# A change to a kernel

A Trainium2 kernel in raw Bass. Each change is traced through the code before it is run; then its result is given, and at the end why.

## The inputs

From the reference program:

~~~python
kernel_name = 'mk_dlrm_tower_d1_rec_r8_1d3df1'
~~~

The reference program's inputs, by name, type and shape:

~~~text
dense_ctx: float32 [1024, 16]
ids: int32 [1024, 39]
tbl_0: float32 [125000, 16]
tbl_1: float32 [125000, 16]
tbl_2: float32 [1000, 16]
tbl_3: float32 [1250, 16]
tbl_4: float32 [12500, 16]
tbl_5: float32 [1250, 16]
tbl_6: float32 [12500, 16]
tbl_7: float32 [12500, 16]
tbl_8: float32 [125000, 16]
tbl_9: float32 [125000, 16]
tbl_10: float32 [1000, 16]
tbl_11: float32 [125000, 16]
tbl_12: float32 [125000, 16]
tbl_13: float32 [1000, 16]
tbl_14: float32 [1250, 16]
tbl_15: float32 [125000, 16]
tbl_16: float32 [1000, 16]
tbl_17: float32 [1250, 16]
tbl_18: float32 [12500, 16]
tbl_19: float32 [12500, 16]
tbl_20: float32 [12500, 16]
tbl_21: float32 [1250, 16]
tbl_22: float32 [1250, 16]
tbl_23: float32 [1250, 16]
tbl_24: float32 [1250, 16]
tbl_25: float32 [12500, 16]
tbl_26: float32 [12500, 16]
tbl_27: float32 [12500, 16]
tbl_28: float32 [12500, 16]
tbl_29: float32 [1250, 16]
tbl_30: float32 [1000, 16]
tbl_31: float32 [1250, 16]
tbl_32: float32 [12500, 16]
tbl_33: float32 [1250, 16]
tbl_34: float32 [12500, 16]
tbl_35: float32 [1250, 16]
tbl_36: float32 [12500, 16]
tbl_37: float32 [12500, 16]
tbl_38: float32 [1000, 16]
W_top1: float32 [400, 512]
b_top1: float32 [512]
W_top2: float32 [512, 256]
b_top2: float32 [256]
W_top3: float32 [256, 1]
L0_rec_f0: float32 [1521, 128]
L0_rec_f1: float32 [4992, 128]
L0_rec_f2: float32 [4992, 128]
~~~

## The kernel

This version passes the check below. Parts that the changes do not touch are left out, as marked.

~~~python
import numpy as np
import concourse.bass as bass
from concourse import mybir
from concourse.alu_op_type import AluOpType as ALU
from contextlib import ExitStack
FP32 = mybir.dt.float32
F32R = mybir.dt.float32r
INT32 = mybir.dt.int32
ACT = mybir.ActivationFunctionType
AX = mybir.AxisListType
P = 128
B, F, D, M, DENSE = 1024, 39, 16, 128, 16
H1, H2 = 512, 256
GROUPS = B // P
TILES = D
TQ = 4
QUADS = TILES // TQ
COLS = TQ * P
ROT = F // 2 + 1
RPC = 3
CHUNKS = -(-ROT // RPC)
FPB = 4
BANKS = -(-F // FPB)
RING = 4
SLOTS = TILES * BANKS
ACT_BANKS = ((1, 4, 6, 9), (1, 4, 6, 9))
BLK = 8
NBLK = P // BLK
NARR = 8
FX = F + 1
ALL_QUADS = GROUPS * QUADS
HALF = D // 2
XW = RPC * F + 1
def bank_features(u):
    return range(FPB * u, min(F, FPB * u + FPB))
def features_of(act, i, u=BANKS):
    return sum(len(bank_features(k)) for k in range(u) if (k in ACT_BANKS[i % 2]) == act)
def features_before(act, i, u=0):
    return sum(features_of(act, k) for k in range(i)) + (features_of(act, i, u) if u else 0)
NA, ND = features_before(True, TILES), features_before(False, TILES)
SUMS = max(features_of(True, i) for i in range(2)) + 2
def halvings(n):
    steps, left = [], []
    while n > 1:
        steps.append((0, n // 2, n // 2))
        if n % 2:
            left.append(n - 1)
        n //= 2
    while len(left) > 1:
        steps.append((0, left.pop(), 1))
    return steps if left else steps[:-1], (left or [1])[0]
def steps_before(i):
    return sum(len(halvings(features_of(True, k) + 2)[0]) for k in range(i))
QSLOTS = TQ * BANKS
T_AT, XT_AT = -16, -14
Z_AT = [-4 + 4 * c for c in range(CHUNKS)]
HI_AT = [at + 2 for at in Z_AT]
LO_AT = [at + 3 for at in Z_AT]
L0_AT = [at + 9 for at in Z_AT]
X1H_AT, X1L_AT, S0_AT = L0_AT[-1] + 1, L0_AT[-1] + 2, L0_AT[-1] + 4
DT_SLOT = 18
P2_SLOT = [27 + 4 * t for t in range(NBLK)]
S2_SLOT, S2_PER_SLOT = 114, 2
MLP1_SLOT, MLP2_SLOT, MLP3_SLOT = 140, 148, 154
S0_COPY_SLOT = 149
XP0_AT = [XT_AT - QSLOTS + 1 + k for k in range(QUADS - 1)]
XP_SLOT = [94 + 4 * q for q in range(QUADS)]
GATHER_LAST, GATHER_FROM = 8, 11
GATHER_TILES = GATHER_LAST + TILES - GATHER_FROM
def rows_of(c):
    return F * min(RPC, ROT - RPC * c)
def slabs_of(c):
    return min(RPC, ROT - RPC * c)
def build(nc, ids, dense, tables, w0, w1, w2, wt1, bt1, wt2, bt2, wt3, c_ident, c_sel, c_mask, y):
    ctx = ExitStack()
    with ctx:
        def sb(name, shape, dt=FP32):
            return ctx.enter_context(nc.sbuf_tensor(name, shape, dt))
        def pb(name, shape):
            return ctx.enter_context(nc.psum_tensor(name, shape, FP32))
        def sem(name):
            return ctx.enter_context(nc.semaphore(name))
        ident = sb("ident", [P, P])
# ... lines 84 to 93 left out
        ids_all = sb("ids_all", [P, GROUPS, F], INT32)
        xg = sb("xg", [P, F * D])
        xp = sb("xp", [P, 2, D, XW])
        xt = sb("xt", [2 * F, COLS])
        x_rot = sb("x_rot", [RPC * F, CHUNKS, COLS])
        z_hi = sb("z_hi", [RPC * F, 2, COLS], F32R)
        z_lo = sb("z_lo", [RPC * F, 2, COLS], F32R)
        x1_hi = sb("x1_hi", [M, 2, COLS], F32R)
        x1_lo = sb("x1_lo", [M, 2, COLS], F32R)
# ... lines 103 to 106 left out
        p2 = sb("p2", [M, FX, P])
        s0_acc = sb("s0_acc", [M, P])
        s0_quad = sb("s0_quad", [M, P])
        s0_in = sb("s0_in", [M, P])
        s2_in = sb("s2_in", [M, P])
        dense_sb = sb("dense_sb", [P, DENSE])
        dense_t = sb("dense_t", [P, P])
        h1 = sb("h1", [P, H1 // P, P])
        h2 = sb("h2", [P, H2 // P, P])
        y_sb = sb("y_sb", [1, P])
        w1_stage = p2[:, 0:F, :].rearrange("g f m -> g (f m)")
        z0 = parts[0:RPC * F].rearrange("p a s m -> p (a s m)")[:, 0:CHUNKS * COLS].rearrange("p (c n) -> p c n", n=COLS)
        va, vb, vs = x2[0:RPC * F, 0:CHUNKS, :], x2[0:RPC * F, CHUNKS:2 * CHUNKS, :], x2r[0:RPC * F, 0:CHUNKS, :]
        w0_twice = nc.dram_tensor("w0_twice", (2, F, 2 * F, M), FP32).ap()
        xt_rows = nc.dram_tensor("xt_rows", (2 * F, COLS), FP32).ap()
        x0_rows = nc.dram_tensor("x0_rows", (P, D, FX), FP32).ap()
        u_ps = [pb(f"u_ps{i}", [P, FPB * M]) for i in range(RING)]
        a_ps = pb("a_ps", [P, COLS])
        z_ps = pb("z_ps", [P, COLS])
        x1_ps = pb("x1_ps", [M, COLS])
        post_ps = pb("post_ps", [P, 512])
# ... lines 128 to 135 left out
        dense_in = sem("dense_in")
        gathered = sem("gathered")
        x0_rows_in = sem("x0_rows_in")
        blk_in = sem("blk_in")
        rot_in = [sem(f"rot_in{c}") for c in range(CHUNKS)]
        x2r_in0 = [sem("x2r_in0")]
        x2r_in1 = [sem(f"x2r_in1_{n}") for n in range(NARR)]
        y_out = sem("y_out")
        xt_rows_in = sem("xt_rows_in")
        zeroed = sem("zeroed")
        blk_zeroed = sem("blk_zeroed")
        v_prep = sem("v_prep")
# ... lines 148 to 150 left out
        w1_bank_ready = sem("w1_bank_ready")
        w1_lo_ready = sem("w1_lo_ready")
        xp_ready = sem("xp_ready")
        xt_ready = sem("xt_ready")
        xt_copied = sem("xt_copied")
        z_ready = sem("z_ready")
        z_hi_ready = sem("z_hi_ready")
        z_lo_ready = sem("z_lo_ready")
        l0_done = sem("l0_done")
        x1_hi_ready = sem("x1_hi_ready")
        x1_lo_ready = sem("x1_lo_ready")
        s0_reduced = sem("s0_reduced")
        s0_added = sem("s0_added")
        s0_in_ready = sem("s0_in_ready")
        u_ready = sem("u_ready")
# ... lines 166 to 168 left out
        x2_ready = sem("x2_ready")
        p2_ready = sem("p2_ready")
        p2_copied = sem("p2_copied")
        s2_ready = sem("s2_ready")
        s2_copied = sem("s2_copied")
        dt_ready = sem("dt_ready")
# ... lines 175 to 178 left out
        h2_copied = sem("h2_copied")
        y_ready = sem("y_ready")
        y_copied = sem("y_copied")
        block = ctx.enter_context(nc.Block())
        def reach(eng, s, value):
            if value > 0:
                eng.wait_ge(s, value)
        def due(j, s, at):
            if (s - at) % QSLOTS:
                return None
            m = (s - at) // QSLOTS + 1
            n = j * QUADS + m
            if m < 0 or n >= ALL_QUADS:
                return None
            return n, m % QUADS, j + m // QUADS
        def chunk_due(j, s, ats):
            for c, at in enumerate(ats):
                if due(j, s, at):
                    return (c, *due(j, s, at))
            return None
        def before_group0():
            return range(min(T_AT, Z_AT[0]) - QSLOTS, 0)
        def by_vector(j, i):
            return j == GROUPS - 1 and i == TILES - 1
        def add_up(eng, j, i):
            s = parts[:, i % 2]
            eng.wait_ge(act_part, j * NA + features_before(True, i + 1))
            eng.wait_ge(dve_part, j * ND + features_before(False, i + 1))
            steps, left = halvings(features_of(True, i) + 2)
            done = j * steps_before(TILES) + steps_before(i)
            for n, (to, of, count) in enumerate(steps):
                if n:
                    eng.wait_ge(add_step, done + n)
                eng.tensor_tensor(s[:, to:to + count], s[:, to:to + count], s[:, of:of + count],
                                  ALU.add).then_inc(add_step, 1)
            eng.wait_ge(add_step, done + len(steps))
            if i == 0:
                reach(eng, x2r_in0[0], j * NBLK * 16)
            if i == TILES // 2:
                for arrived in x2r_in1:
                    reach(eng, arrived, j * NBLK // NARR * 16)
            eng.tensor_tensor(x2[:, i, :], s[:, 0, :], s[:, left, :], ALU.add).then_inc(x2_ready, 1)
        @block.sync
        def _(sp):
# ... lines 223 to 243 left out
                sp.dma_start(wt3_sb[:], wt3.rearrange("(k p) n -> p (k n)", p=P)).then_inc(mlp_in, 16)
                sp.dma_start(bt1_sb[:], bt1.rearrange("(k p) -> p k", p=P)).then_inc(mlp_in, 16)
                sp.dma_start(bt2_sb[:], bt2.rearrange("(k p) -> p k", p=P)).then_inc(mlp_in, 16)
            def rotate(n):
                sp.wait_ge(xt_copied, n + 1)
                reach(sp, z_ready, CHUNKS * n)
                sp.dma_start(xt_rows, xt[:]).then_inc(xt_rows_in, 16)
                sp.wait_ge(xt_rows_in, 16 * (n + 1))
                for c in range(CHUNKS):
                    stretches = bass.AP(tensor=xt_rows.tensor, offset=xt_rows.offset + RPC * c * COLS,
                                        ap=[[COLS, slabs_of(c)], [COLS, F], [1, COLS]])
                    sp.dma_start(x_rot[0:rows_of(c), c, :], stretches).then_inc(rot_in[c], 16)
            def regroup(half, arrived):
                rows = BLK * HALF
                for t in range(NBLK):
                    sp.dma_start(x2r[half * rows:(half + 1) * rows, t, :],
                                 x2[BLK * t:BLK * (t + 1), half * HALF:(half + 1) * HALF, :]
                                 ).then_inc(arrived[t * len(arrived) // NBLK], 16)
            def blocks(g):
                sp.wait_ge(xp_ready, QUADS * (g + 1))
                reach(sp, blk_in, BLK * 2 * 16 * g)
                sp.dma_start(x0_rows, xp[:, g % 2, :, XW - FX:XW]).then_inc(x0_rows_in, 16)
                sp.wait_ge(x0_rows_in, 16 * (g + 1))
                reach(sp, p2_ready, NBLK * g)
                for half in range(2):
                    for b in range(BLK):
                        row = (half * BLK + b) * HALF
                        sp.dma_start(blk[row:row + HALF, :, FX * b:FX * (b + 1)],
                                     x0_rows.rearrange("(t b) d f -> b d t f", b=BLK)[b, half * HALF:(half + 1) * HALF]
                                     ).then_inc(blk_in, 16)
            def store_y(g):
                sp.wait_ge(y_copied, g + 1)
                sp.dma_start(y[bass.ts(g, P), :].rearrange("b n -> n b"), y_sb[:]).then_inc(y_out, 16)
            def last_half(g):
                sp.wait_ge(x2_ready, (g + 1) * TILES)
                reach(sp, p2_ready, NBLK * g)
                regroup(1, x2r_in1)
            rotate(0)
            rotate(1)
            sp.wait_ge(blk_zeroed, 1)
            for j in range(GROUPS):
                if j > 0:
                    last_half(j - 1)
                if j > 1:
                    store_y(j - 2)
                if QUADS * j + 2 < ALL_QUADS:
                    rotate(QUADS * j + 2)
                reach(sp, dt_ready, j)
                sp.dma_start(dense_sb[:], dense[bass.ts(j, P), :]).then_inc(dense_in, 16)
                rotate(QUADS * j + 3)
                sp.wait_ge(x2_ready, j * TILES + TILES // 2)
                reach(sp, p2_ready, NBLK * j)
                regroup(0, x2r_in0)
                blocks(j)
                for m in (4, 5):
                    if QUADS * j + m < ALL_QUADS:
                        rotate(QUADS * j + m)
            last_half(GROUPS - 1)
            store_y(GROUPS - 2)
            store_y(GROUPS - 1)
            sp.wait_ge(y_out, 16 * GROUPS)
        @block.gpsimd
        def _(pool):
            def gathers(g, first, last):
                if first == 0:
                    reach(pool, xp_ready, QUADS * g)
                for f in range(first, last):
                    pool.indirect_dma_start(xg[:, D * f:D * (f + 1)], None, tables[f],
                                            bass.IndirectOffsetOnAxis(ap=ids_all[:, g, f:f + 1], axis=0)).then_inc(gathered, 16)
            def spread(n):
                return min(F, -(-F * n // GATHER_TILES))
            pool.wait_ge(ids0_in, 16)
            gathers(0, 0, F)
            pool.wait_ge(ids_in, 16)
            gathers(1, 0, spread(TILES - GATHER_FROM))
            pool.wait_ge(v_prep, CHUNKS + 2)
            for j in range(GROUPS):
                for i in range(TILES):
                    if i < GATHER_LAST and j + 1 < GROUPS:
                        n = i + TILES - GATHER_FROM
                        gathers(j + 1, spread(n), spread(n + 1))
                    if i >= GATHER_FROM and j + 2 < GROUPS:
                        n = i - GATHER_FROM
                        gathers(j + 2, spread(n), spread(n + 1))
                    if not by_vector(j, i):
                        add_up(pool, j, i)
        @block.tensor
        def _(pe):
            def transpose_x0(n, q, g):
                pe.wait_ge(xp_ready, n + 1)
                reach(pe, z_ready, CHUNKS * n)
                for r in range(TQ):
                    last = pe.transpose(a_ps[0:RPC * F, r * P:(r + 1) * P],
                                        xp[:, g % 2, q * TQ + r, 0:RPC * F], ident[:])
                last.then_inc(xt_ready, 1)
            def layer0(n, q, c):
                if c == 0:
                    reach(pe, x1_hi_ready, n)
                    reach(pe, x1_lo_ready, n)
                    reach(pe, s0_reduced, n)
                rows, k = rows_of(c), (CHUNKS * q + c) % 2
                if n == 0:
                    pe.wait_ge(z_ready, c + 1)
                    pe.matmul(x1_ps[:], vs[0:rows, c, :], z0[0:rows, c, :],
                              start=(c == 0), stop=(c == CHUNKS - 1)).then_inc(l0_done, 1)
                    return
                pe.wait_ge(z_hi_ready, CHUNKS * (n - 1) + c + 1)
                pe.wait_ge(z_lo_ready, CHUNKS * (n - 1) + c + 1)
                terms = ((v_hi, z_hi), (v_lo, z_hi), (v_hi, z_lo))
                for i, (v, zz) in enumerate(terms):
                    last = pe.matmul(x1_ps[:], v[0:rows, c, :], zz[0:rows, k, :],
                                     start=(c == 0 and i == 0), stop=(c == CHUNKS - 1 and i == 2))
                last.then_inc(l0_done, 1)
            def layer1(j, i, u):
# ... lines 358 to 375 left out
                for k, (x1, w) in enumerate(terms):
                    last = pe.matmul(out, x1[:, q % 2, r * P:(r + 1) * P], w[:, cols], start=(k == 0), stop=(k == 2))
                last.then_inc(u_ready, 1)
            def post(g, s, banks=(post_ps,)):
                if s == DT_SLOT:
                    pe.wait_ge(dense_in, 16 * (g + 1))
                    pe.matmul(post_ps[0:DENSE, 384:512], dense_sb[:], ident[:], start=True, stop=True).then_inc(dt_ready, 1)
                if s in P2_SLOT:
                    t = P2_SLOT.index(s)
                    if t == 0:
                        pe.wait_ge(x2r_in0[0], NBLK * 16 * (g + 1))
                        pe.wait_ge(blk_in, BLK * 2 * 16 * (g + 1))
                        pe.wait_ge(dt_copied, g + 1)
# ... lines 389 to 392 left out
                    pe.matmul(banks[t % len(banks)][:, 0:BLK * FX], x2r[:, t, :], blk[:, t, :],
                              start=True, stop=True).then_inc(p2_ready, 1)
                first = (s - S2_SLOT) * S2_PER_SLOT
                if 0 <= first < F:
                    if first == 0:
                        pe.wait_ge(p2_copied, NBLK * (g + 1))
                    for f in range(first, min(F, first + S2_PER_SLOT)):
                        last = pe.matmul(post_ps[:, 0:P], w2_sb[:, f, :], p2[:, f, :], start=(f == 0), stop=(f == F - 1))
                    if f == F - 1:
                        last.then_inc(s2_ready, 1)
                if MLP1_SLOT <= s < MLP1_SLOT + H1 // P:
                    n = s - MLP1_SLOT
# ... lines 405 to 420 left out
                if s == MLP3_SLOT:
                    pe.wait_ge(h2_copied, (g + 1) * (H2 // P))
                    for k in range(H2 // P):
                        last = pe.matmul(post_ps[0:1, 0:P], wt3_sb[:, k:k + 1], h2[:, k, :],
                                         start=(k == 0), stop=(k == H2 // P - 1))
                    last.then_inc(y_ready, 1)
            def ahead(j, s):
                if due(j, s, T_AT):
                    transpose_x0(*due(j, s, T_AT))
                if chunk_due(j, s, L0_AT):
                    c, n, q, _ = chunk_due(j, s, L0_AT)
                    layer0(n, q, c)
            pe.wait_ge(ident_in, 16)
            pe.wait_ge(v_prep, CHUNKS + 2)
            for s in before_group0():
                ahead(0, s)
            pe.wait_ge(v_hi_ready, 1)
            pe.wait_ge(v_lo_ready, 1)
            pe.wait_ge(w1_hi_ready, BANKS)
            pe.wait_ge(w1_lo_ready, BANKS)
            pe.wait_ge(w2_in, 16)
            pe.wait_ge(mlp_in, 16 * 6)
# ... lines 443 to 453 left out
        @block.scalar
        def _(act):
            act.dma_start(w1_stage, w1.rearrange("(f g) m -> g f m", g=M)).then_inc(w1_in, 16)
            def permute_x0(g, q):
                act.wait_ge(gathered, 16 * F * (g + 1))
                reach(act, xt_ready, QUADS * (g - 1))
                reach(act, dve_part, ND * (g - 1))
                reach(act, act_part, NA * (g - 1))
                reach(act, x0_rows_in, 16 * (g - 1))
                act.activation(xp[:, g % 2, TQ * q:TQ * (q + 1), 0:RPC * F].rearrange("p d (r f) -> p d r f", f=F),
                               xg[:].rearrange("p (f d) -> p d f", d=D)[:, TQ * q:TQ * (q + 1), :].unsqueeze(2).broadcast_to([P, TQ, RPC, F]),
                               ACT.Copy).then_inc(xp_ready, 1)
            def ahead(j, s):
                if due(j, s, XT_AT):
                    n, q, _ = due(j, s, XT_AT)
                    act.wait_ge(xt_ready, n + 1)
                    reach(act, xt_rows_in, 16 * n)
                    act.activation(xt[:], a_ps[0:2 * F, :], ACT.Copy).then_inc(xt_copied, 1)
                if chunk_due(j, s, HI_AT) and chunk_due(j, s, HI_AT)[1] > 0:
                    c, n, q, _ = chunk_due(j, s, HI_AT)
                    rows, k = rows_of(c), (CHUNKS * q + c) % 2
                    act.wait_ge(z_ready, CHUNKS * n + c + 1)
                    reach(act, l0_done, CHUNKS * n + c - 1)
                    act.activation(z_hi[0:rows, k, :], z_ps[0:rows, :], ACT.Copy).then_inc(z_hi_ready, 1)
                if due(j, s, X1H_AT):
                    n, q, _ = due(j, s, X1H_AT)
                    act.wait_ge(l0_done, CHUNKS * (n + 1))
                    reach(act, u_ready, QSLOTS * (n - 1))
                    act.activation(x1_hi[:, q % 2, :], x1_ps[:], ACT.Copy).then_inc(x1_hi_ready, 1)
            def post(g, s, banks=(post_ps,)):
                if s == DT_SLOT + 1:
                    act.wait_ge(dt_ready, g + 1)
                    act.activation(dense_t[0:DENSE, :], post_ps[0:DENSE, 384:512], ACT.Copy).then_inc(dt_copied, 1)
                for t in range(NBLK):
                    if s == P2_SLOT[t] + 1:
                        act.wait_ge(p2_ready, NBLK * g + t + 1)
                        act.activation(p2[:, :, BLK * t:BLK * (t + 1)],
                                       banks[t % len(banks)][:, 0:BLK * FX].rearrange("p (b f) -> p f b", f=FX),
                                       ACT.Copy).then_inc(p2_copied, 1)
                if s == S2_SLOT + F // S2_PER_SLOT + 1:
                    act.wait_ge(s2_ready, g + 1)
                    act.activation(s2_in[:], post_ps[:, 0:P], ACT.Copy).then_inc(s2_copied, 1)
                if s == MLP1_SLOT + H1 // P:
                    act.wait_ge(h1_ready, g + 1)
                    for n in range(H1 // P):
                        act.activation(h1[:, n, :], post_ps[:, n * P:(n + 1) * P], ACT.Relu,
                                       bias=bt1_sb[:, n:n + 1]).then_inc(h1_copied, 1)
                if s == MLP2_SLOT + H2 // P:
                    act.wait_ge(h2_ready, g + 1)
                    for n in range(H2 // P):
                        act.activation(h2[:, n, :], post_ps[:, n * P:(n + 1) * P], ACT.Relu,
                                       bias=bt2_sb[:, n:n + 1]).then_inc(h2_copied, 1)
                if s == MLP3_SLOT + 1:
                    act.wait_ge(y_ready, g + 1)
                    reach(act, y_out, 16 * g)
                    act.activation(y_sb[:], post_ps[0:1, 0:P], ACT.Copy).then_inc(y_copied, 1)
# ... lines 510 to 517 left out
            for c in range(CHUNKS):
                last = act.activation(v_hi[0:rows_of(c), c, :], vs[0:rows_of(c), c, :], ACT.Copy)
            last.then_inc(v_hi_ready, 1)
            permute_x0(0, 0)
            for s in before_group0():
                ahead(0, s)
                if s in XP0_AT:
                    permute_x0(0, XP0_AT.index(s) + 1)
            act.wait_ge(w1_lo_ready, BANKS)
            act.wait_ge(mlp_in, 16 * 6)
            for j in range(GROUPS):
                act.wait_ge(xp_ready, QUADS * (j + 1))
                for s in range(SLOTS):
                    i, u = divmod(s, BANKS)
                    if u in ACT_BANKS[i % 2]:
# ... lines 533 to 535 left out
                        for k, f in enumerate(bank_features(u)):
                            act.activation(parts[:, i % 2, features_of(True, i, u) + k, :],
                                           u_ps[s % RING][:, k * M:(k + 1) * M], ACT.Copy,
                                           scale=xp[:, j % 2, i, f:f + 1]).then_inc(act_part, 1)
                    if s in XP_SLOT and j + 1 < GROUPS:
                        permute_x0(j + 1, XP_SLOT.index(s))
                    ahead(j, s)
                    if j > 0:
                        post(j - 1, s)
            for s in range(SLOTS):
                post(GROUPS - 1, s, (post_ps, *u_ps[0:3]))
        @block.vector
        def _(dve):
            def ahead(j, s):
                if chunk_due(j, s, LO_AT) and chunk_due(j, s, LO_AT)[1] > 0:
                    c, n, q, _ = chunk_due(j, s, LO_AT)
                    rows, k = rows_of(c), (CHUNKS * q + c) % 2
                    dve.wait_ge(z_hi_ready, CHUNKS * (n - 1) + c + 1)
                    reach(dve, l0_done, CHUNKS * n + c - 1)
                    dve.tensor_tensor(z_lo[0:rows, k, :], z_ps[0:rows, :], z_hi[0:rows, k, :].bitcast(FP32),
                                      ALU.subtract).then_inc(z_lo_ready, 1)
                if chunk_due(j, s, Z_AT):
                    c, n, q, _ = chunk_due(j, s, Z_AT)
                    rows = rows_of(c)
                    if c == 0:
                        dve.wait_ge(xt_copied, n + 1)
                    dve.wait_ge(rot_in[c], 16 * (n + 1))
                    reach(dve, z_lo_ready, CHUNKS * (n - 1) + c)
                    dve.tensor_tensor(z0[0:rows, c, :] if n == 0 else z_ps[0:rows, :], a_ps[0:rows, :], x_rot[0:rows, c, :],
                                      ALU.mult).then_inc(z_ready, 1)
                if due(j, s, X1L_AT):
                    n, q, _ = due(j, s, X1L_AT)
                    dve.wait_ge(x1_hi_ready, n + 1)
                    reach(dve, u_ready, QSLOTS * (n - 1))
                    dve.tensor_tensor(x1_lo[:, q % 2, :], x1_ps[:], x1_hi[:, q % 2, :].bitcast(FP32),
                                      ALU.subtract).then_inc(x1_lo_ready, 1)
                if due(j, s, S0_AT):
                    n, q, g = due(j, s, S0_AT)
                    reach(dve, s0_added, n)
                    if q == 0:
                        reach(dve, s0_in_ready, g)
                    dve.tensor_reduce(s0_acc[:] if q == 0 else s0_quad[:], x1_ps[:].rearrange("m (d b) -> m b d", b=P),
                                      AX.X, ALU.add).then_inc(s0_reduced, 1)
                    dve.wait_ge(s0_reduced, n + 1)
                    if q == 0:
                        dve.nop().then_inc(s0_added, 1)
                    else:
                        dve.tensor_tensor(s0_acc[:], s0_acc[:], s0_quad[:], ALU.add).then_inc(s0_added, 1)
            dve.memset(xp[:, :, :, XW - 1:XW], 1.0).then_inc(zeroed, 1)
            dve.memset(dense_t[:], 0.0).then_inc(zeroed, 1)
            dve.memset(wt1_sb[:, 3, :], 0.0).then_inc(zeroed, 1)
# ... lines 587 to 600 left out
            for c in range(CHUNKS):
                last = dve.tensor_tensor(v_lo[0:rows_of(c), c, :], vs[0:rows_of(c), c, :],
                                         v_hi[0:rows_of(c), c, :].bitcast(FP32), ALU.subtract)
            last.then_inc(v_lo_ready, 1)
            for s in before_group0():
                ahead(0, s)
            for j in range(GROUPS):
                dve.wait_ge(xp_ready, QUADS * (j + 1))
                for s in range(SLOTS):
                    i, u = divmod(s, BANKS)
                    if u not in ACT_BANKS[i % 2]:
# ... lines 612 to 639 left out
def kernel(**inputs):
# ... lines 641 to 644 left out
    def given(name, a):
        a = np.ascontiguousarray(a)
        arrays[name] = a
        return nc.dram_tensor(name, a.shape, mybir.dt.from_np(a.dtype), kind="ExternalInput").ap()
    ids = given("ids", inputs["ids"])
    dense = given("dense_ctx", inputs["dense_ctx"])
# ... lines 651 to 657 left out
    y = nc.dram_tensor("y", (B, 1), FP32, kind="ExternalOutput").ap()
# ... lines 659 to 662 left out
~~~

## The check

Each version is built for the chip and then run in the instruction-level simulator with its race detector on. The run must end, and the outputs must be finite and agree with the reference within bounds. A version can fail by a data race, a semaphore race, a deadlock, NaN or inf, wrong values, a read of memory that it has not written, or a refusal by the build. The simulator fills memory that was never written with NaN and refuses most reads of bytes that still belong to an earlier tile.

## Change 1, to the kernel above

~~~diff
--- before.py
+++ after.py
@@ -27,6 +27,7 @@
 BLK = 8
 NBLK = P // BLK
 NARR = 8
+XR_ACT, XR_DVE = (2, 4, 6), (0, 1, 3, 5)
 FX = F + 1
 ALL_QUADS = GROUPS * QUADS
 HALF = D // 2
@@ -52,20 +53,21 @@
 def steps_before(i):
     return sum(len(halvings(features_of(True, k) + 2)[0]) for k in range(i))
 QSLOTS = TQ * BANKS
-T_AT, XT_AT = -16, -14
+A_AT = -10
 Z_AT = [-4 + 4 * c for c in range(CHUNKS)]
-HI_AT = [at + 2 for at in Z_AT]
-LO_AT = [at + 3 for at in Z_AT]
-L0_AT = [at + 9 for at in Z_AT]
-X1H_AT, X1L_AT, S0_AT = L0_AT[-1] + 1, L0_AT[-1] + 2, L0_AT[-1] + 4
+Z1_AT = [5 + 3 * c for c in range(CHUNKS)]
+HI, LO, L0 = 2, 3, 9
+X1H_AT, X1L_AT, S0_AT = Z_AT[-1] + L0 + 1, Z_AT[-1] + L0 + 2, Z_AT[-1] + L0 + 4
 DT_SLOT = 18
 P2_SLOT = [27 + 4 * t for t in range(NBLK)]
 S2_SLOT, S2_PER_SLOT = 114, 2
 MLP1_SLOT, MLP2_SLOT, MLP3_SLOT = 140, 148, 154
 S0_COPY_SLOT = 149
-XP0_AT = [XT_AT - QSLOTS + 1 + k for k in range(QUADS - 1)]
-XP_SLOT = [94 + 4 * q for q in range(QUADS)]
-GATHER_LAST, GATHER_FROM = 8, 11
+XP_SLOT = [82 + 4 * q for q in range(QUADS)]
+XP_T_SLOT = (93, 99, 158, SLOTS + 2)
+XT_AFTER = 2
+LAST_HALF_SLOT, Y_SLOT, DENSE_SLOT, HALF_SLOT, BLOCKS_SLOT = 11, 15, 16, 96, 112
+GATHER_LAST, GATHER_FROM = 7, 10
 GATHER_TILES = GATHER_LAST + TILES - GATHER_FROM
 def rows_of(c):
     return F * min(RPC, ROT - RPC * c)
@@ -94,7 +96,7 @@
         ids_all = sb("ids_all", [P, GROUPS, F], INT32)
         xg = sb("xg", [P, F * D])
         xp = sb("xp", [P, 2, D, XW])
-        xt = sb("xt", [2 * F, COLS])
+        xt = sb("xt", [RPC * F, 2, COLS])
         x_rot = sb("x_rot", [RPC * F, CHUNKS, COLS])
         z_hi = sb("z_hi", [RPC * F, 2, COLS], F32R)
         z_lo = sb("z_lo", [RPC * F, 2, COLS], F32R)
@@ -111,14 +113,14 @@
         s2_in = sb("s2_in", [M, P])
         dense_sb = sb("dense_sb", [P, DENSE])
         dense_t = sb("dense_t", [P, P])
-        h1 = sb("h1", [P, H1 // P, P])
-        h2 = sb("h2", [P, H2 // P, P])
+        h1, h2 = p2[:, 0:H1 // P, :], p2[:, H1 // P:H1 // P + H2 // P, :]
         y_sb = sb("y_sb", [1, P])
         w1_stage = p2[:, 0:F, :].rearrange("g f m -> g (f m)")
         z0 = parts[0:RPC * F].rearrange("p a s m -> p (a s m)")[:, 0:CHUNKS * COLS].rearrange("p (c n) -> p c n", n=COLS)
+        xr = p2[:].rearrange("g f m -> g (f m)")[:, 0:CHUNKS * TQ * RPC * F].rearrange("g (c d p) -> g c d p", c=CHUNKS, d=TQ)
         va, vb, vs = x2[0:RPC * F, 0:CHUNKS, :], x2[0:RPC * F, CHUNKS:2 * CHUNKS, :], x2r[0:RPC * F, 0:CHUNKS, :]
         w0_twice = nc.dram_tensor("w0_twice", (2, F, 2 * F, M), FP32).ap()
-        xt_rows = nc.dram_tensor("xt_rows", (2 * F, COLS), FP32).ap()
+        xt_rows = nc.dram_tensor("xt_rows", (2 * QUADS, 2 * F, COLS), FP32).ap()
         x0_rows = nc.dram_tensor("x0_rows", (P, D, FX), FP32).ap()
         u_ps = [pb(f"u_ps{i}", [P, FPB * M]) for i in range(RING)]
         a_ps = pb("a_ps", [P, COLS])
@@ -151,6 +153,11 @@
         w1_bank_ready = sem("w1_bank_ready")
         w1_lo_ready = sem("w1_lo_ready")
         xp_ready = sem("xp_ready")
+        xp0_ready = sem("xp0_ready")
+        xr_act = sem("xr_act")
+        xr_dve = sem("xr_dve")
+        rot0_ready = sem("rot0_ready")
+        a_ready = sem("a_ready")
         xt_ready = sem("xt_ready")
         xt_copied = sem("xt_copied")
         z_ready = sem("z_ready")
@@ -179,27 +186,44 @@
         h2_copied = sem("h2_copied")
         y_ready = sem("y_ready")
         y_copied = sem("y_copied")
+        first_banks = (*u_ps, z_ps)
         block = ctx.enter_context(nc.Block())
         def reach(eng, s, value):
             if value > 0:
                 eng.wait_ge(s, value)
-        def due(j, s, at):
-            if (s - at) % QSLOTS:
-                return None
-            m = (s - at) // QSLOTS + 1
-            n = j * QUADS + m
-            if m < 0 or n >= ALL_QUADS:
-                return None
-            return n, m % QUADS, j + m // QUADS
-        def chunk_due(j, s, ats):
-            for c, at in enumerate(ats):
-                if due(j, s, at):
-                    return (c, *due(j, s, at))
+        def due(j, s, at, at1=None):
+            for m in range(QUADS + 2):
+                n = j * QUADS + m
+                slot = (m - 1) * QSLOTS + (at1 if n == 1 and at1 is not None else at)
+                if s == slot and 0 < n < ALL_QUADS:
+                    return n, m % QUADS, j + m // QUADS
             return None
-        def before_group0():
-            return range(min(T_AT, Z_AT[0]) - QSLOTS, 0)
+        def chunk_due(j, s, later):
+            for c in range(CHUNKS):
+                if due(j, s, Z_AT[c] + later, Z1_AT[c] + later):
+                    return (c, *due(j, s, Z_AT[c] + later, Z1_AT[c] + later))
+            return None
+        def next_x0(j, s, later):
+            for q, slot in enumerate(XP_T_SLOT):
+                g = j + 1 - (slot + later) // SLOTS
+                if s == (slot + later) % SLOTS and g < GROUPS and QUADS * g + q >= QUADS - 1:
+                    return QUADS * g + q
+            return None
+        def xp_is_ready(eng, g, quads=QUADS):
+            eng.wait_ge(xp_ready, 1 + QUADS * (g - 1) + quads if g else 1)
+            if g == 0 and quads > 1:
+                eng.wait_ge(xp0_ready, quads - 1)
         def by_vector(j, i):
             return j == GROUPS - 1 and i == TILES - 1
+        def permute_x0(copy, g, q):
+            return copy(xp[:, g % 2, TQ * q:TQ * (q + 1), 0:RPC * F].rearrange("p d (r f) -> p d r f", f=F),
+                        xg[:].rearrange("p (f d) -> p d f", d=D)[:, TQ * q:TQ * (q + 1), :].unsqueeze(2)
+                        .broadcast_to([P, TQ, RPC, F]))
+        def rotate_x0(copy, c):
+            first = xp[:, 0, 0:TQ, RPC * c:RPC * c + F]
+            stretches = bass.AP(tensor=first.tensor, offset=first.offset,
+                                ap=[first.ap[0], first.ap[1], [1, slabs_of(c)], first.ap[2]])
+            return copy(xr[:, c, :, 0:rows_of(c)].rearrange("p d (k f) -> p d k f", f=F), stretches)
         def add_up(eng, j, i):
             s = parts[:, i % 2]
             eng.wait_ge(act_part, j * NA + features_before(True, i + 1))
@@ -244,15 +268,18 @@
                 sp.dma_start(wt3_sb[:], wt3.rearrange("(k p) n -> p (k n)", p=P)).then_inc(mlp_in, 16)
                 sp.dma_start(bt1_sb[:], bt1.rearrange("(k p) -> p k", p=P)).then_inc(mlp_in, 16)
                 sp.dma_start(bt2_sb[:], bt2.rearrange("(k p) -> p k", p=P)).then_inc(mlp_in, 16)
-            def rotate(n):
+            def store_xt(n):
                 sp.wait_ge(xt_copied, n + 1)
-                reach(sp, z_ready, CHUNKS * n)
-                sp.dma_start(xt_rows, xt[:]).then_inc(xt_rows_in, 16)
-                sp.wait_ge(xt_rows_in, 16 * (n + 1))
-                for c in range(CHUNKS):
-                    stretches = bass.AP(tensor=xt_rows.tensor, offset=xt_rows.offset + RPC * c * COLS,
-                                        ap=[[COLS, slabs_of(c)], [COLS, F], [1, COLS]])
-                    sp.dma_start(x_rot[0:rows_of(c), c, :], stretches).then_inc(rot_in[c], 16)
+                reach(sp, z_ready, CHUNKS * (n - 2 * QUADS + 1))
+                sp.dma_start(xt_rows[n % (2 * QUADS)], xt[0:2 * F, n % 2, :]).then_inc(xt_rows_in, 16)
+            def rotate(n, c):
+                sp.wait_ge(xt_rows_in, 16 * n)
+                if n > 1:
+                    sp.wait_ge(z_ready, CHUNKS * (n - 1) + c + 1)
+                rows = xt_rows[n % (2 * QUADS)]
+                stretches = bass.AP(tensor=rows.tensor, offset=rows.offset + RPC * c * COLS,
+                                    ap=[[COLS, slabs_of(c)], [COLS, F], [1, COLS]])
+                sp.dma_start(x_rot[0:rows_of(c), c, :], stretches).then_inc(rot_in[c], 16)
             def regroup(half, arrived):
                 rows = BLK * HALF
                 for t in range(NBLK):
@@ -260,7 +287,7 @@
                                  x2[BLK * t:BLK * (t + 1), half * HALF:(half + 1) * HALF, :]
                                  ).then_inc(arrived[t * len(arrived) // NBLK], 16)
             def blocks(g):
-                sp.wait_ge(xp_ready, QUADS * (g + 1))
+                xp_is_ready(sp, g)
                 reach(sp, blk_in, BLK * 2 * 16 * g)
                 sp.dma_start(x0_rows, xp[:, g % 2, :, XW - FX:XW]).then_inc(x0_rows_in, 16)
                 sp.wait_ge(x0_rows_in, 16 * (g + 1))
@@ -278,26 +305,32 @@
                 sp.wait_ge(x2_ready, (g + 1) * TILES)
                 reach(sp, p2_ready, NBLK * g)
                 regroup(1, x2r_in1)
-            rotate(0)
-            rotate(1)
+            store_xt(1)
+            for c in range(CHUNKS):
+                rotate(1, c)
+            store_xt(2)
             sp.wait_ge(blk_zeroed, 1)
             for j in range(GROUPS):
-                if j > 0:
-                    last_half(j - 1)
-                if j > 1:
-                    store_y(j - 2)
-                if QUADS * j + 2 < ALL_QUADS:
-                    rotate(QUADS * j + 2)
-                reach(sp, dt_ready, j)
-                sp.dma_start(dense_sb[:], dense[bass.ts(j, P), :]).then_inc(dense_in, 16)
-                rotate(QUADS * j + 3)
-                sp.wait_ge(x2_ready, j * TILES + TILES // 2)
-                reach(sp, p2_ready, NBLK * j)
-                regroup(0, x2r_in0)
-                blocks(j)
-                for m in (4, 5):
-                    if QUADS * j + m < ALL_QUADS:
-                        rotate(QUADS * j + m)
+                for s in range(SLOTS):
+                    if s == LAST_HALF_SLOT and j > 0:
+                        last_half(j - 1)
+                    if s == Y_SLOT and j > 1:
+                        store_y(j - 2)
+                    if s == DENSE_SLOT:
+                        reach(sp, dt_ready, j)
+                        sp.dma_start(dense_sb[:], dense[bass.ts(j, P), :]).then_inc(dense_in, 16)
+                    if s == HALF_SLOT:
+                        sp.wait_ge(x2_ready, j * TILES + TILES // 2)
+                        reach(sp, p2_ready, NBLK * j)
+                        regroup(0, x2r_in0)
+                    if s == BLOCKS_SLOT:
+                        blocks(j)
+                    if next_x0(j, s, XT_AFTER):
+                        store_xt(next_x0(j, s, XT_AFTER))
+                    if chunk_due(j, s, 0):
+                        c, n, q, _ = chunk_due(j, s, 0)
+                        if n + 1 < ALL_QUADS:
+                            rotate(n + 1, c)
             last_half(GROUPS - 1)
             store_y(GROUPS - 2)
             store_y(GROUPS - 1)
@@ -305,8 +338,8 @@
         @block.gpsimd
         def _(pool):
             def gathers(g, first, last):
-                if first == 0:
-                    reach(pool, xp_ready, QUADS * g)
+                if first == 0 and g > 0:
+                    xp_is_ready(pool, g - 1)
                 for f in range(first, last):
                     pool.indirect_dma_start(xg[:, D * f:D * (f + 1)], None, tables[f],
                                             bass.IndirectOffsetOnAxis(ap=ids_all[:, g, f:f + 1], axis=0)).then_inc(gathered, 16)
@@ -314,6 +347,9 @@
                 return min(F, -(-F * n // GATHER_TILES))
             pool.wait_ge(ids0_in, 16)
             gathers(0, 0, F)
+            pool.wait_ge(gathered, 16 * F)
+            for q in range(1, QUADS):
+                permute_x0(pool.tensor_copy, 0, q).then_inc(xp0_ready, 1)
             pool.wait_ge(ids_in, 16)
             gathers(1, 0, spread(TILES - GATHER_FROM))
             pool.wait_ge(v_prep, CHUNKS + 2)
@@ -329,13 +365,30 @@
                         add_up(pool, j, i)
         @block.tensor
         def _(pe):
-            def transpose_x0(n, q, g):
-                pe.wait_ge(xp_ready, n + 1)
-                reach(pe, z_ready, CHUNKS * n)
+            def transpose_x0(n):
+                g, q = divmod(n, QUADS)
+                xp_is_ready(pe, g, q + 1)
+                if n > 1:
+                    pe.wait_ge(xt_copied, n)
+                if q == 0:
+                    reach(pe, p2_copied, NBLK * (g - 1))
+                if q > 1:
+                    reach(pe, y_copied, g - 1)
+                out = post_ps if n else a_ps
                 for r in range(TQ):
-                    last = pe.transpose(a_ps[0:RPC * F, r * P:(r + 1) * P],
-                                        xp[:, g % 2, q * TQ + r, 0:RPC * F], ident[:])
+                    last = pe.transpose(out[0:RPC * F, r * P:(r + 1) * P], xp[:, g % 2, q * TQ + r, 0:RPC * F], ident[:])
                 last.then_inc(xt_ready, 1)
+            def transpose_rotated(c):
+                if c in XR_ACT:
+                    pe.wait_ge(xr_act, XR_ACT.index(c) + 1)
+                else:
+                    pe.wait_ge(xr_dve, XR_DVE.index(c) + 1)
+                if c >= len(first_banks):
+                    pe.wait_ge(z_ready, c - len(first_banks) + 1)
+                rows = rows_of(c)
+                for r in range(TQ):
+                    last = pe.transpose(first_banks[c % len(first_banks)][0:rows, r * P:(r + 1) * P], xr[:, c, r, 0:rows], ident[:])
+                last.then_inc(rot0_ready, 1)
             def layer0(n, q, c):
                 if c == 0:
                     reach(pe, x1_hi_ready, n)
@@ -379,6 +432,7 @@
             def post(g, s, banks=(post_ps,)):
                 if s == DT_SLOT:
                     pe.wait_ge(dense_in, 16 * (g + 1))
+                    pe.wait_ge(xt_copied, QUADS * min(g + 2, GROUPS))
                     pe.matmul(post_ps[0:DENSE, 384:512], dense_sb[:], ident[:], start=True, stop=True).then_inc(dt_ready, 1)
                 if s in P2_SLOT:
                     t = P2_SLOT.index(s)
@@ -396,6 +450,7 @@
                 if 0 <= first < F:
                     if first == 0:
                         pe.wait_ge(p2_copied, NBLK * (g + 1))
+                        reach(pe, xt_copied, min(QUADS * (g + 2) + 2, ALL_QUADS))
                     for f in range(first, min(F, first + S2_PER_SLOT)):
                         last = pe.matmul(post_ps[:, 0:P], w2_sb[:, f, :], p2[:, f, :], start=(f == 0), stop=(f == F - 1))
                     if f == F - 1:
@@ -425,15 +480,23 @@
                                          start=(k == 0), stop=(k == H2 // P - 1))
                     last.then_inc(y_ready, 1)
             def ahead(j, s):
-                if due(j, s, T_AT):
-                    transpose_x0(*due(j, s, T_AT))
-                if chunk_due(j, s, L0_AT):
-                    c, n, q, _ = chunk_due(j, s, L0_AT)
+                if next_x0(j, s, 0):
+                    transpose_x0(next_x0(j, s, 0))
+                if chunk_due(j, s, L0):
+                    c, n, q, _ = chunk_due(j, s, L0)
                     layer0(n, q, c)
             pe.wait_ge(ident_in, 16)
             pe.wait_ge(v_prep, CHUNKS + 2)
-            for s in before_group0():
-                ahead(0, s)
+            pe.wait_ge(w1_lo_ready, BANKS)
+            transpose_x0(0)
+            for c in range(CHUNKS + 2):
+                if c < CHUNKS:
+                    transpose_rotated(c)
+                if c >= 2:
+                    layer0(0, 0, c - 2)
+                if c == 2:
+                    transpose_x0(1)
+            transpose_x0(2)
             pe.wait_ge(v_hi_ready, 1)
             pe.wait_ge(v_lo_ready, 1)
             pe.wait_ge(w1_hi_ready, BANKS)
@@ -454,32 +517,41 @@
         @block.scalar
         def _(act):
             act.dma_start(w1_stage, w1.rearrange("(f g) m -> g f m", g=M)).then_inc(w1_in, 16)
-            def permute_x0(g, q):
+            def permute(g, q):
                 act.wait_ge(gathered, 16 * F * (g + 1))
                 reach(act, xt_ready, QUADS * (g - 1))
                 reach(act, dve_part, ND * (g - 1))
                 reach(act, act_part, NA * (g - 1))
                 reach(act, x0_rows_in, 16 * (g - 1))
-                act.activation(xp[:, g % 2, TQ * q:TQ * (q + 1), 0:RPC * F].rearrange("p d (r f) -> p d r f", f=F),
-                               xg[:].rearrange("p (f d) -> p d f", d=D)[:, TQ * q:TQ * (q + 1), :].unsqueeze(2).broadcast_to([P, TQ, RPC, F]),
-                               ACT.Copy).then_inc(xp_ready, 1)
+                permute_x0(lambda out, x: act.activation(out, x, ACT.Copy), g, q).then_inc(xp_ready, 1)
+            def copy_xt(n):
+                act.wait_ge(xt_ready, n + 1)
+                reach(act, a_ready, n - 2)
+                if n == 2:
+                    act.wait_ge(z_ready, CHUNKS)
+                reach(act, xt_rows_in, 16 * (n - 2))
+                act.activation(xt[:, n % 2, :], (post_ps if n else a_ps)[0:RPC * F, :], ACT.Copy).then_inc(xt_copied, 1)
+            def stand_by(n):
+                act.wait_ge(xt_copied, n + 1)
+                act.wait_ge(z_ready, CHUNKS * n)
+                act.activation(a_ps[0:RPC * F, :], xt[:, n % 2, :], ACT.Copy).then_inc(a_ready, 1)
+            def x1_high(n):
+                act.wait_ge(l0_done, CHUNKS * (n + 1))
+                reach(act, u_ready, QSLOTS * (n - 1))
+                act.activation(x1_hi[:, n % 2, :], x1_ps[:], ACT.Copy).then_inc(x1_hi_ready, 1)
             def ahead(j, s):
-                if due(j, s, XT_AT):
-                    n, q, _ = due(j, s, XT_AT)
-                    act.wait_ge(xt_ready, n + 1)
-                    reach(act, xt_rows_in, 16 * n)
-                    act.activation(xt[:], a_ps[0:2 * F, :], ACT.Copy).then_inc(xt_copied, 1)
-                if chunk_due(j, s, HI_AT) and chunk_due(j, s, HI_AT)[1] > 0:
-                    c, n, q, _ = chunk_due(j, s, HI_AT)
+                if next_x0(j, s, XT_AFTER):
+                    copy_xt(next_x0(j, s, XT_AFTER))
+                if due(j, s, A_AT, 0) and due(j, s, A_AT, 0)[0] > 1:
+                    stand_by(due(j, s, A_AT, 0)[0])
+                if chunk_due(j, s, HI):
+                    c, n, q, _ = chunk_due(j, s, HI)
                     rows, k = rows_of(c), (CHUNKS * q + c) % 2
                     act.wait_ge(z_ready, CHUNKS * n + c + 1)
                     reach(act, l0_done, CHUNKS * n + c - 1)
                     act.activation(z_hi[0:rows, k, :], z_ps[0:rows, :], ACT.Copy).then_inc(z_hi_ready, 1)
                 if due(j, s, X1H_AT):
-                    n, q, _ = due(j, s, X1H_AT)
-                    act.wait_ge(l0_done, CHUNKS * (n + 1))
-                    reach(act, u_ready, QSLOTS * (n - 1))
-                    act.activation(x1_hi[:, q % 2, :], x1_ps[:], ACT.Copy).then_inc(x1_hi_ready, 1)
+                    x1_high(due(j, s, X1H_AT)[0])
             def post(g, s, banks=(post_ps,)):
                 if s == DT_SLOT + 1:
                     act.wait_ge(dt_ready, g + 1)
@@ -518,15 +590,22 @@
             for c in range(CHUNKS):
                 last = act.activation(v_hi[0:rows_of(c), c, :], vs[0:rows_of(c), c, :], ACT.Copy)
             last.then_inc(v_hi_ready, 1)
-            permute_x0(0, 0)
-            for s in before_group0():
-                ahead(0, s)
-                if s in XP0_AT:
-                    permute_x0(0, XP0_AT.index(s) + 1)
+            permute(0, 0)
             act.wait_ge(w1_lo_ready, BANKS)
+            act.wait_ge(xp_ready, 1)
+            for c in XR_ACT[:2]:
+                rotate_x0(lambda out, x: act.activation(out, x, ACT.Copy), c).then_inc(xr_act, 1)
+                if c == XR_ACT[0]:
+                    copy_xt(0)
+            copy_xt(1)
+            for c in XR_ACT[2:]:
+                rotate_x0(lambda out, x: act.activation(out, x, ACT.Copy), c).then_inc(xr_act, 1)
+            stand_by(1)
+            x1_high(0)
+            copy_xt(2)
             act.wait_ge(mlp_in, 16 * 6)
             for j in range(GROUPS):
-                act.wait_ge(xp_ready, QUADS * (j + 1))
+                xp_is_ready(act, j)
                 for s in range(SLOTS):
                     i, u = divmod(s, BANKS)
                     if u in ACT_BANKS[i % 2]:
@@ -538,7 +617,7 @@
                                            u_ps[s % RING][:, k * M:(k + 1) * M], ACT.Copy,
                                            scale=xp[:, j % 2, i, f:f + 1]).then_inc(act_part, 1)
                     if s in XP_SLOT and j + 1 < GROUPS:
-                        permute_x0(j + 1, XP_SLOT.index(s))
+                        permute(j + 1, XP_SLOT.index(s))
                     ahead(j, s)
                     if j > 0:
                         post(j - 1, s)
@@ -547,40 +626,48 @@
         @block.vector
         def _(dve):
             def ahead(j, s):
-                if chunk_due(j, s, LO_AT) and chunk_due(j, s, LO_AT)[1] > 0:
-                    c, n, q, _ = chunk_due(j, s, LO_AT)
+                if chunk_due(j, s, LO):
+                    c, n, q, _ = chunk_due(j, s, LO)
                     rows, k = rows_of(c), (CHUNKS * q + c) % 2
                     dve.wait_ge(z_hi_ready, CHUNKS * (n - 1) + c + 1)
                     reach(dve, l0_done, CHUNKS * n + c - 1)
                     dve.tensor_tensor(z_lo[0:rows, k, :], z_ps[0:rows, :], z_hi[0:rows, k, :].bitcast(FP32),
                                       ALU.subtract).then_inc(z_lo_ready, 1)
-                if chunk_due(j, s, Z_AT):
-                    c, n, q, _ = chunk_due(j, s, Z_AT)
+                if chunk_due(j, s, 0):
+                    c, n, q, _ = chunk_due(j, s, 0)
                     rows = rows_of(c)
                     if c == 0:
-                        dve.wait_ge(xt_copied, n + 1)
-                    dve.wait_ge(rot_in[c], 16 * (n + 1))
+                        dve.wait_ge(a_ready, n)
+                    dve.wait_ge(rot_in[c], 16 * n)
                     reach(dve, z_lo_ready, CHUNKS * (n - 1) + c)
-                    dve.tensor_tensor(z0[0:rows, c, :] if n == 0 else z_ps[0:rows, :], a_ps[0:rows, :], x_rot[0:rows, c, :],
-                                      ALU.mult).then_inc(z_ready, 1)
+                    dve.tensor_tensor(z_ps[0:rows, :], a_ps[0:rows, :], x_rot[0:rows, c, :], ALU.mult).then_inc(z_ready, 1)
                 if due(j, s, X1L_AT):
-                    n, q, _ = due(j, s, X1L_AT)
-                    dve.wait_ge(x1_hi_ready, n + 1)
-                    reach(dve, u_ready, QSLOTS * (n - 1))
-                    dve.tensor_tensor(x1_lo[:, q % 2, :], x1_ps[:], x1_hi[:, q % 2, :].bitcast(FP32),
-                                      ALU.subtract).then_inc(x1_lo_ready, 1)
+                    x1_low(due(j, s, X1L_AT)[0])
                 if due(j, s, S0_AT):
-                    n, q, g = due(j, s, S0_AT)
-                    reach(dve, s0_added, n)
-                    if q == 0:
-                        reach(dve, s0_in_ready, g)
-                    dve.tensor_reduce(s0_acc[:] if q == 0 else s0_quad[:], x1_ps[:].rearrange("m (d b) -> m b d", b=P),
-                                      AX.X, ALU.add).then_inc(s0_reduced, 1)
-                    dve.wait_ge(s0_reduced, n + 1)
-                    if q == 0:
-                        dve.nop().then_inc(s0_added, 1)
-                    else:
-                        dve.tensor_tensor(s0_acc[:], s0_acc[:], s0_quad[:], ALU.add).then_inc(s0_added, 1)
+                    sum_x1(due(j, s, S0_AT)[0])
+            def x1_low(n):
+                dve.wait_ge(x1_hi_ready, n + 1)
+                reach(dve, u_ready, QSLOTS * (n - 1))
+                dve.tensor_tensor(x1_lo[:, n % 2, :], x1_ps[:], x1_hi[:, n % 2, :].bitcast(FP32),
+                                  ALU.subtract).then_inc(x1_lo_ready, 1)
+            def sum_x1(n):
+                g, q = divmod(n, QUADS)
+                reach(dve, s0_added, n)
+                if q == 0:
+                    reach(dve, s0_in_ready, g)
+                dve.tensor_reduce(s0_acc[:] if q == 0 else s0_quad[:], x1_ps[:].rearrange("m (d b) -> m b d", b=P),
+                                  AX.X, ALU.add).then_inc(s0_reduced, 1)
+                dve.wait_ge(s0_reduced, n + 1)
+                if q == 0:
+                    dve.nop().then_inc(s0_added, 1)
+                else:
+                    dve.tensor_tensor(s0_acc[:], s0_acc[:], s0_quad[:], ALU.add).then_inc(s0_added, 1)
+            def first_product(c):
+                rows = rows_of(c)
+                dve.wait_ge(xt_copied, 1)
+                dve.wait_ge(rot0_ready, c + 1)
+                dve.tensor_tensor(z0[0:rows, c, :], first_banks[c % len(first_banks)][0:rows, :], xt[0:rows, 0, :],
+                                  ALU.mult).then_inc(z_ready, 1)
             dve.memset(xp[:, :, :, XW - 1:XW], 1.0).then_inc(zeroed, 1)
             dve.memset(dense_t[:], 0.0).then_inc(zeroed, 1)
             dve.memset(wt1_sb[:, 3, :], 0.0).then_inc(zeroed, 1)
@@ -602,10 +689,18 @@
                 last = dve.tensor_tensor(v_lo[0:rows_of(c), c, :], vs[0:rows_of(c), c, :],
                                          v_hi[0:rows_of(c), c, :].bitcast(FP32), ALU.subtract)
             last.then_inc(v_lo_ready, 1)
-            for s in before_group0():
-                ahead(0, s)
+            dve.wait_ge(w1_lo_ready, BANKS)
+            dve.wait_ge(xp_ready, 1)
+            for c in XR_DVE[:2]:
+                rotate_x0(dve.tensor_copy, c).then_inc(xr_dve, 1)
+            for c in range(CHUNKS):
+                if c < len(XR_DVE) - 2:
+                    rotate_x0(dve.tensor_copy, XR_DVE[c + 2]).then_inc(xr_dve, 1)
+                first_product(c)
+            x1_low(0)
+            sum_x1(0)
             for j in range(GROUPS):
-                dve.wait_ge(xp_ready, QUADS * (j + 1))
+                xp_is_ready(dve, j)
                 for s in range(SLOTS):
                     i, u = divmod(s, BANKS)
                     if u not in ACT_BANKS[i % 2]:
~~~

### Trace

1. Hunks in order.
- Constants: `XR_ACT`, `XR_DVE`; `A_AT`, `Z1_AT`, offsets `HI, LO, L0`; new `XP_SLOT`, `XP_T_SLOT`, `XT_AFTER`, SP slot numbers, gather bounds.
- Buffers: `xt` becomes [117, 2, 512]; `h1`, `h2` and `xr` alias `p2`; `xt_rows` gets 8 DRAM copies.
- Semaphores: `xp0_ready`, `xr_act`, `xr_dve`, `rot0_ready`, `a_ready`.
- Helpers: `due`, `chunk_due`, `next_x0`, `xp_is_ready`, `permute_x0`, `rotate_x0`.
- SP: `rotate` is split into `store_xt(n)` and `rotate(n, c)`; the group loop becomes a slot loop.
- Pool: permutes quads 1..3 of group 0.
- PE: transposes go to `post_ps`; quad 0 is transposed already rotated.
- ACT: `copy_xt`, `stand_by`, `x1_high`; DVE: `first_product`, `x1_low`, `sum_x1`.

2. Numbers: CHUNKS = 7, QSLOTS = 40, SLOTS = 160, QUADS = 4, ALL_QUADS = 32. `Z_AT` = -4, 0, 4, 8, 12, 16, 20. `Z1_AT` = 5, 8, ..., 23. X1H_AT = 30, X1L_AT = 31, S0_AT = 33.

3. `due` by hand. `slot = (m - 1) * QSLOTS + at`, n = 4j + m. For j = 0 the products of n = 1 fall on slots 5..23, n = 2 on 36..60, n = 3 on 76..100, n = 4 on 116..140, and n = 5 starts at 156. For j = 1, n = 5 continues at 0..20. Each (n, c) appears once.

4. Quad 1 runs on a late schedule while X1H_AT stays at 30. Does ACT at slot 30 block PE from slot 32, where layer0(1, 1, 6) is issued (23 + 9)? RING is 4, so PE's slot 32 needs only slot 28 drained, which ACT and DVE did before their slots 30 and 31. HI for chunk c stands at slot 7 + 3c and needs L0 of chunk c-2, at PE slot 8 + 3c. That is one slot ahead, again inside the ring. The exact waits of `layer1` are left out. Nothing printed closes a cycle here.

5. Quad 0 at startup. PE waits `w1_lo_ready`, so `w1_stage` in `p2` is finished with before `xr` is used; ACT and DVE wait on it too before `rotate_x0`. The size of `xr` is 7*4*117 = 3276 elements, against 40*128 = 5120 in `p2`. `rotate_x0` for c = 6 covers slabs 18, 19 and features to 19 + 38 = 57, below 117. z_ps holds c = 4 and is next written after all first products, by DVE behind its wait for `a_ready` 1, which `stand_by(1)` raises after `z_ready` 7. Closed.

6. Pool copy: `permute_x0(pool.tensor_copy, 0, q)` reads `xg` and writes `xp`, both SBUF, legal for GpSimd. It writes columns 0..116 of each row; column 117 is the memset. `gathers(1, ...)` waits through `xp_is_ready(pool, 0)` for `xp_ready` 1 and `xp0_ready` 3. That covers every reader of `xg`.

7. `a_ps`: `stand_by(n)` waits `z_ready` 7n, so every reader of the preceding quad is done. `a_ready` reaches n after `stand_by(n)`, and DVE waits `a_ready` n. For n = 1 the write follows `copy_xt(0)` by `xt_copied` 2 and all first products by `z_ready` 7. Closed.

8. Stores of `xt`. `next_x0(j, s, XT_AFTER)` adds 2 to (93, 99, 158, 162), giving 95, 101, 160, 164. With `g = j + 1 - (slot + later) // SLOTS`, SP issues store 4j+4 at slot 95, 4j+5 at 101, 4j+2 at slot 0 (not for j = 0, where 2 < 3) and 4j+3 at slot 4. In j = 0, stores 1 and 2 precede the loop, store 3 is at slot 4, store 4 at 95 and store 5 at 101.

9. Can the wait for store 2 be met by store 3? `rotate(2, 0)` at slot 5 does `sp.wait_ge(xt_rows_in, 32)`, after store 3 was issued at slot 4. `store_xt(3)` waits `xt_copied` 4; `copy_xt(3)` waits `xt_rows_in` 16 only. No printed wait makes store 2 complete before store 3 starts. The Trainium skill, on DMA semaphores, says that two DMAs in flight sharing one semaphore can fill each other's count. The order is thus possible but not certain to go wrong: store 2 was issued before the whole of slots 0..4, so it normally has landed. This is a possible semaphore race.

10. Rotations against stores. Does every `rotate(n + 1, c)` stand behind its store in SP's own order? SP issues it at `chunk_due(j, s, 0)` for n.
- n = 1, slots 5..23: rotate(2, c) needs 32. Stores 1 and 2 are issued.
- n = 2, slots 36..60: rotate(3, c) needs 48. Store 3 was issued at slot 4.
- n = 3, slots 76..100: rotate(4, c) needs `xt_rows_in` 64. Store 4 is issued at slot 95.
At slot 76, `due(0, 76, -4, 5)` with m = 3 gives 2*40 - 4 = 76 and n = 3. 3 + 1 < 32, so `rotate(4, 0)` is called.

11. What can raise `xt_rows_in` by then? Only `store_xt` increments it in the printed code. The old count of 16*(n+1) from n = 0 passed, so the left-out lines are not another source. Stores 1, 2, 3 give 48. The line `sp.wait_ge(xt_rows_in, 16 * n)` with n = 4 asks for 64. The missing 16 come from a DMA that the same SP stream issues at slot 95, after this wait. SP never leaves slot 76.

12. Could the wait be skipped or the store sit earlier? `rotate` waits unconditionally. `store_xt(next_x0(...))` precedes `rotate` only within one slot. At slots 5..94 of j = 0, `next_x0` with later = 2 matches nothing. ACT permutes group 1's quad 0 at slot 82 (`XP_SLOT[0]`), and PE transposes it at 93. No second SP stream exists, so the stop is certain.

13. Consequence: SP never issues `regroup(0, ...)` at slot 96 or `rotate(4, ...)`. DVE stops at `rot_in[0]` 64 in slot 116 and the others follow. The run cannot end.

14. Forecast. The self-blocked wait of step 11 is certain on every schedule. The shared count of step 9 is met earlier but depends on store 2 being still in flight or on how strictly the detector treats one queue; it ranks second. A hang is forecast.

Verdict before the run: it deadlocks (chance of passing: 4 in 100).

### Result

The version failed with a semaphore race.

~~~text
SemaphoreRace: SP (I-96) waits for semaphore $129 xt_rows_in >= 32, which can be met by SP (I-91) (incremented it to 32) and also by SP (I-94) (incremented it to 48): on hardware the wait may pass after either.
~~~

## Trying a fix

Step 9 names it: SP I-96 is the wait of `rotate(2, 0)` for `xt_rows_in` >= 32; I-91 is store 2, I-94 store 3 (to 48). Each store must follow its predecessor's completion. Step 11's stop at 64 is mended too, and `rotate(6, 0)` likewise precedes its store.

~~~diff
--- before.py
+++ after.py
@@ -67,4 +67,5 @@
 XP_T_SLOT = (93, 99, 158, SLOTS + 2)
 XT_AFTER = 2
+ROT_AFTER = 20
 LAST_HALF_SLOT, Y_SLOT, DENSE_SLOT, HALF_SLOT, BLOCKS_SLOT = 11, 15, 16, 96, 112
 GATHER_LAST, GATHER_FROM = 7, 10
@@ -272,4 +273,5 @@
                 sp.wait_ge(xt_copied, n + 1)
                 reach(sp, z_ready, CHUNKS * (n - 2 * QUADS + 1))
+                reach(sp, xt_rows_in, 16 * (n - 1))
                 sp.dma_start(xt_rows[n % (2 * QUADS)], xt[0:2 * F, n % 2, :]).then_inc(xt_rows_in, 16)
             def rotate(n, c):
@@ -328,6 +330,6 @@
                     if next_x0(j, s, XT_AFTER):
                         store_xt(next_x0(j, s, XT_AFTER))
-                    if chunk_due(j, s, 0):
-                        c, n, q, _ = chunk_due(j, s, 0)
+                    if chunk_due(j, s, ROT_AFTER):
+                        c, n, q, _ = chunk_due(j, s, ROT_AFTER)
                         if n + 1 < ALL_QUADS:
                             rotate(n + 1, c)
~~~

Store n now starts only after 16 * (n - 1), so its increments follow those that earlier waits count. Rotations of quad 4 move from 76..100 to 96..120, behind the store at 95 and 20 slots before their products; `rotate(6, 0)` moves to slot 16 of group 1, behind the store at slot 0. The risk is a cycle through SP's dense, regroup or block waits, which now precede some rotations, or a fault in left-out lines. Recounting finds no cycle. Chance of passing: 77 in 100.

The patched version passed the check.

The run confirms both mends together: no race is reported and the run ends; neither hunk was tested alone, and the patched version was not run on a chip. The patch cures both faults. It gives up the overlap of one store of `xt` with the next. "Each store must follow its predecessor's completion" is too strong: a semaphore for each parity would also separate the counts.

## Why change 1 failed

The deciding rule stands in the message and in the Trainium skill on DMA semaphores: two DMAs in flight on one semaphore can fill each other's count. Before the change, a wait for `16 * (n + 1)` right after each store kept only one in flight. A chip could have let `rotate(2, 0)` read rows that had not landed (not run). The second fault's rule: where the increments that a wait needs can come only from its own stream, they must be issued before it there.

The trace in hindsight. Step 9 reached the right wait and both stores, but called the race only possible because store 2 "normally has landed". That assumed timing counts. The check asks whether any wait orders the increments, and step 9 had itself found no printed wait that does. Step 14 then ranked the slot 76 hang first, although it placed the race earlier in SP's stream, at slot 5. The race detector reported that earlier wait, so the hang was never reached.

`copy_xt(4)` also waits for 32 on the shared count, but it could not pass before store 2 had landed: at slot 78 ACT waits for `z_ready` 22, and that product needs `rotate(3, 0)`, which waits for all 48 before store 4 is issued.

The hang of steps 10 to 12 holds by the code, though no run showed it. Step 10 stopped at quad 4; quad 6 had the same inversion, with `rotate(6, 0)` at slot 156 and its store at 160. In the patched version `ROT_AFTER` puts both behind their stores.

To carry over. When a change lets a second DMA start before the first is awaited, check each cumulative wait on their shared semaphore: unless the waiting engine's earlier waits already show that count reached (as for `copy_xt(4)`), the increments that it does not count must be ordered after those that it counts, or after the wait itself. If they are ordered after neither, and the waiting engine's earlier waits do not already show that count reached, count the race as certain for the detector, and rank it by where that wait stands in the stream rather than by likely timing.
